# A change to a kernel

A Trainium2 kernel in Tile for eight cores. Each change is traced through the code before it is run; then its result is given, and at the end why.

## The reference

~~~python
import numpy as np
import jax
import jax.numpy as jnp
def _softmax(x, axis=-1):
    return jax.nn.softmax(x, axis=axis)
def _gelu(x):
    return jax.nn.gelu(x, approximate=True)
def _silu(x):
    return jax.nn.silu(x)
def _sigmoid(x):
    return jax.nn.sigmoid(x)
def _layernorm(x, axis=-1, eps=1e-5):
    m = jnp.mean(x, axis=axis, keepdims=True)
    v = jnp.var(x, axis=axis, keepdims=True)
    return (x - m) / jnp.sqrt(v + eps)
def _scatter_add(tgt, idx, src, axis=0):
    return tgt.at[idx].add(src)
def _segment_sum(src, seg, n):
    return jax.ops.segment_sum(src, seg, n)
kernel_name = 'mk_rec_standalone_d1_rec_18f4fe'
def setup_float32(seed: int = 0):
    np.random.seed(seed)
    _w = jnp.asarray
    def _rec_inputs():
        import jax
        import jax.numpy as jnp
        _rk = jax.random.key(0)
        r_inputs = 7.22013e-05 + 1.00017 * jax.random.normal(jax.random.fold_in(_rk, 1), (4096, 32, 64), jnp.float32)
        return r_inputs
    r_inputs = _rec_inputs()
    def _L0_rec_setup():
        import jax, jax.numpy as jnp
        import numpy as np
        key = jax.random.key(0)
        k1, k2 = jax.random.split(key)
        B, F, D = (4096, 32, 64)
        P = F * (F - 1) // 2
        inputs = jax.random.normal(k1, (B, F, D), dtype=jnp.float32)
        W = jax.random.normal(k2, (P, D, D), dtype=jnp.float32) * 0.05
        return {'inputs': inputs, 'W': W}
    _L0_rec_all = _L0_rec_setup()
    _L0_rec_in = {k: v for k, v in _L0_rec_all.items() if k in ('W', )}
    del _L0_rec_all
    return {
        "r_inputs": r_inputs,
        "L0_rec_W": _L0_rec_in["W"],
    }
def reference_float32(r_inputs, L0_rec_W):
    import jax
    import jax.numpy as jnp
    def _L0_rec_ref(inputs, W):
        import jax, jax.numpy as jnp
        import numpy as np
        F = inputs.shape[1]
        idx_i, idx_j = np.triu_indices(F, k=1)
        vi = inputs[:, idx_i, :]
        vj = inputs[:, idx_j, :]
        vidots = jnp.einsum('bpd,pde->bpe', vi, W)
        return vidots * vj
    y = _L0_rec_ref(r_inputs, L0_rec_W)
    return y
def setup_inputs():
    return {k: jnp.asarray(v).astype(jnp.bfloat16) for k, v in setup_float32(0).items()}
def reference(**inputs):
    out = reference_float32(**{k: v.astype(jnp.float32) for k, v in inputs.items()})
    return jax.tree.map(lambda v: v.astype(jnp.bfloat16), out)
~~~

## The kernel

This version passes the check below.

~~~python
from concourse import mybir, masks
import concourse.bass as bass
from concourse.libnrt import PhysicalAddress
from concourse.replica_groups import get_dma_mask_from_physical, logical_to_physical_core_id
Pool = mybir.EngineType.Pool
ORDERED = {mybir.EngineType.PE, mybir.EngineType.DVE, mybir.EngineType.Activation, mybir.EngineType.SP}
MULT = mybir.AluOpType.mult
F, D, NP = 32, 64, 496
GROUP = 1024
NG = 4
CMAX = 32 * D
CBIG = 34 * D
FIRST = (8, 12)
I0 = 23
J0 = I0 + 1
NT = F - I0
LOCAL = (0, 4, 7, 5, 6)
def input_shard_spec():
    return {}
def pair_off(i):
    return sum(F - 1 - q for q in range(i))
def w_off(i):
    return sum(F - 1 - q for q in range(i % 2, i, 2))
def segments(c0, c1):
    out = []
    for i in range(F - 1):
        a, b = pair_off(i) * D, pair_off(i + 1) * D
        lo, hi = max(a, c0), min(b, c1)
        if lo < hi:
            out.append((i, lo, hi))
    return out
def chunk_list(g):
    if g == 0:
        sizes = [(q, q) for q in FIRST] + [(CMAX // D, CBIG // D)] * 13 + [(24, CBIG // D)]
        assert [sum(c) for c in zip(*sizes)] == [pair_off(I0), NP]
    else:
        sizes = [(32, 32)] * 15 + [(16, 16)]
        assert sum(a for a, _ in sizes) == NP
    res, p = [], [0, 0]
    for size in sizes:
        res.append(tuple((a * D, (a + q) * D) for a, q in zip(p, size)))
        p = [a + q for a, q in zip(p, size)]
    return res
def kernel(tc, ins, outs):
    nc = tc.nc
    dt = mybir.dt.bfloat16
    f32 = mybir.dt.float32
    x = ins["r_inputs"][:, :, :].rearrange("b f d -> b (f d)")
    w = ins["L0_rec_W"]
    out = outs[0][:, :, :].rearrange("b q e -> b (q e)")
    with (
        tc.sbuf_pool(name="const", bufs=1) as cpool,
        tc.sbuf_pool(name="xp", bufs=2) as xpool,
        tc.sbuf_pool(name="xt", bufs=1) as xtpool,
        tc.sbuf_pool(name="st", bufs=2) as spool,
        tc.sbuf_pool(name="rb", bufs=3) as rpool,
        tc.psum_pool(name="ps", bufs=3) as ppool,
        tc.psum_pool(name="pt", bufs=2) as tpool,
    ):
        ident = cpool.tile([128, 128], dt, name="ident")
        masks.make_identity(nc, ident[:])
        wsb = cpool.tile([128, 256 * D], dt, name="wsb")
        xs0 = xpool.tile([128, 3, F * D], dt, name="xs")
        xs1 = xpool.tile([128, 3, F * D], dt, name="xs")
        xbuf = {0: xs0, 1: xs1}
        xflat = xs1[:].rearrange("p s c -> p (s c)")
        place = {0: 9, 4: 8, 7: 7, 6: 6, 5: 5}
        xlocal = {b: xflat[:, k * NT * D:(k + 1) * NT * D] for b, k in place.items()}
        act = nc.scalar
        def load_w(i, q0=0, q1=None, eng=nc.sync):
            n = (F - 1 - i if q1 is None else q1) - q0
            po = pair_off(i) + q0
            wo = w_off(i) + q0
            dst = wsb[(i % 2) * 64:(i % 2) * 64 + 64, wo * D:(wo + n) * D]
            eng.dma_start(
                out=dst.rearrange("d (p e) -> d p e", e=D),
                in_=w[po:po + n, :, :].rearrange("p d e -> d p e"),
            )
        act.dma_start(out=xlocal[0], in_=x[0:128, I0 * D:F * D])
        span = pair_off(F - 1) * D - pair_off(I0) * D
        free = w_off(F - 1) * D - 4 * span
        wlocal = wsb[0:64, free - span:free]
        def load_wlocal(i0, i1, eng=nc.sync):
            p0, p1, q = pair_off(i0), pair_off(i1), pair_off(I0)
            eng.dma_start(
                out=wlocal[:, (p0 - q) * D:(p1 - q) * D].rearrange("d (p e) -> d p e", e=D),
                in_=w[p0:p1, :, :].rearrange("p d e -> d p e"),
            )
        load_wlocal(J0, J0 + 2, act)
        pid = nc.partition_id()
        def load_x(g, s, f0=0, f1=F, eng=nc.sync):
            row = g * GROUP + (pid // 2 if s == 0 else pid % 4 + 3 if s == 1 else 7) * 128
            eng.dma_start(out=xbuf[g][:, s, f0 * D:f1 * D], in_=x[bass.ds(row, 128), f0 * D:f1 * D])
        def transpose_x(xs, xT, s, m0, m1, copy=nc.scalar.copy):
            pt = tpool.tile([128, 8 * 128], dt, name="pt")
            for m in range(m0, m1):
                q = m - m0
                nc.tensor.transpose(pt[:, q * 128:(q + 1) * 128], xs[:, s, m * 128:(m + 1) * 128], ident[:])
            copy(xT[:, s, m0 * 128:m1 * 128], pt[:, 0:(m1 - m0) * 128])
        def compute(xs, xT, s, st, sc, c0, c1):
            for i, slo, shi in segments(c0, c1):
                h = (i % 2) * 64
                base = pair_off(i) * D
                for lo in range(slo, shi, 1024):
                    hi = min(lo + 1024, shi)
                    ps = ppool.tile([128, 1024], f32, name="ps")
                    for b in range(lo, hi, 512):
                        e = min(b + 512, hi)
                        wc = w_off(i) * D + b - base
                        nc.tensor.matmul(
                            ps[:, b - lo:e - lo],
                            xT[h:h + 64, s, (i // 2) * 128:(i // 2 + 1) * 128],
                            wsb[h:h + 64, wc:wc + e - b],
                            start=True, stop=True,
                        )
                    xc = (i + 1) * D + lo - base
                    nc.vector.tensor_tensor(
                        st[:, sc + lo - c0:sc + hi - c0], ps[:, 0:hi - lo], xs[:, s, xc:xc + hi - lo], MULT
                    )
        def on(s):
            return tc.If(pid > 0 if s == 0 else (pid + 7) % 8 < 3 if s == 1 else pid == 1)
        def local_transpose(xT, b, i0=I0, i1=F - 1, copy=act.copy):
            pt = tpool.tile([128, 8 * 128], dt, name="pt")
            n = (i1 - i0) * 128
            for q in range(i1 - i0):
                nc.tensor.transpose(pt[0:64, q * 128:(q + 1) * 128], xlocal[b][:, (i0 + q - I0) * D:(i0 + q + 1 - I0) * D], ident[:])
            k = (LOCAL.index(b) * (F - 1 - I0) + i0 - I0) * 128
            copy(xT[:].rearrange("p s c -> p (s c)")[0:64, k:k + n], pt[0:64, 0:n])
        def local_compute(xT, b, dst, banks):
            ps = ppool.tile([128, 1024], f32, name="ps")
            muls = []
            for k, bank in enumerate(banks):
                p = k * 512
                for i in bank:
                    n = (F - 1 - i) * D
                    lc = (pair_off(i) - pair_off(I0)) * D
                    t = (LOCAL.index(b) * (F - 1 - I0) + i - I0) * 128
                    xflatT = xT[:].rearrange("p s c -> p (s c)")
                    nc.tensor.matmul(
                        ps[:, p:p + n], xflatT[0:64, t:t + 128], wlocal[:, lc:lc + n], start=True, stop=True
                    )
                    muls.append((lc, p, (i + 1 - I0) * D, n))
                    p += n
            for lc, p, xc, n in muls:
                nc.vector.tensor_tensor(dst[:, lc:lc + n], ps[:, p:p + n], xlocal[b][:, xc:xc + n], MULT)
        def local_store(b, dst, i0=I0, i1=F - 1):
            c0, c1 = pair_off(i0) * D, pair_off(i1) * D
            lc = pair_off(I0) * D
            nc.sync.dma_start(out=out[b * 128:b * 128 + 128, c0:c1], in_=dst[:, c0 - lc:c1 - lc])
        def receive_tiles():
            near = rpool.tile([128, 3 * CMAX], dt, name="near")
            mid = rpool.tile([128, CBIG + 2 * CMAX], dt, name="mid")
            far = rpool.tile([128, 2 * CBIG], dt, name="far")
            return near, mid, far
        def local_load(b, n=1):
            k = place[b]
            nc.sync.dma_start(
                out=xflat[:, k * NT * D:(k + n) * NT * D].rearrange("p (b c) -> p b c", c=NT * D),
                in_=x[b * 128:(b + n) * 128, I0 * D:F * D].rearrange("(b p) c -> p b c", p=128),
            )
        def local_part(xT, dst):
            b0, b1, b2, b3, b4 = LOCAL
            mid_i = J0 + 2
            banks = (((J0,), (J0 + 1,)), ((J0 + 2,), (J0 + 3,)), ((J0 + 4, J0 + 5, J0 + 6),))
            with tc.If(pid == 0):
                load_wlocal(mid_i, F - 1)
                local_load(b1)
                local_load(b2)
                local_load(b3)
                local_load(b4)
                load_wlocal(I0, J0)
                local_transpose(xT, b0, J0, mid_i, nc.vector.tensor_copy)
                local_transpose(xT, b0, mid_i, F - 1)
                local_compute(xT, b0, dst[b0], banks[0][0:1])
                local_compute(xT, b0, dst[b0], banks[0][1:2])
                local_compute(xT, b0, dst[b0], banks[1])
                local_transpose(xT, b1, I0, mid_i, nc.vector.tensor_copy)
                local_compute(xT, b0, dst[b0], banks[2])
                local_transpose(xT, b1, mid_i, F - 1)
                for b, ahead in ((b1, b2), (b2, b3), (b3, b4), (b4, None)):
                    local_compute(xT, b, dst[b], banks[0])
                    if ahead is not None:
                        local_transpose(xT, ahead, I0, mid_i)
                    local_compute(xT, b, dst[b], banks[1])
                    if ahead is not None:
                        local_transpose(xT, ahead, mid_i, F - 1)
                    local_compute(xT, b, dst[b], banks[2])
                local_transpose(xT, b0, I0, J0)
                for b in LOCAL:
                    local_compute(xT, b, dst[b], ((I0,),))
        with tc.manual_schedule(engines=ORDERED):
            w_done = 1
            rounds = 0
            dst = {}
            plan = {
                0: [(0, J0, J0 + 1), (0, J0 + 1, J0 + 2), (0, J0 + 2, J0 + 4), (0, J0 + 4), "f", (4, J0, J0 + 2), "n0", (4, J0 + 2, J0 + 4), (4, J0 + 4), "m0", "m", "n1", "n2", (7, J0)],
                1: ["f", "n0", "m0", "m", (5, J0), "n1", "n2"],
                2: ["f0", "f1", "n0", (0, I0, J0), (4, I0, J0), (7, I0, J0), (5, I0, J0), (6,), "n1", "n2", "m0", "m1", "m2"],
            }
            for g in range(NG):
                chunks = chunk_list(g)
                xT = xtpool.tile([128, 3, 16 * 128], dt, name="xT")
                xs = xbuf[g]
                if g == 0:
                    fa = FIRST[0] + 1
                    p0, p1 = FIRST[0], sum(FIRST)
                    with on(0):
                        load_x(0, 0, 0, fa)
                        load_w(0, 0, p0)
                        load_w(0, p0, p1)
                        load_x(0, 0, fa, F)
                    dst = {b: wsb[:, free + k * span:free + (k + 1) * span] for k, b in enumerate(LOCAL[1:])}
                    dst[LOCAL[0]] = xflat[:, 0:span]
                    local_part(xT, dst)
                    warm = cpool.tile([128, 1], dt, name="warm")
                    act.copy(warm[:], ident[:, 0:1])
                m_done = 0
                for ci, (few, many) in enumerate(chunks):
                    n, big = few[1] - few[0], many[1] - many[0]
                    start = g == 0 and ci < len(FIRST)
                    st = spool.tile([128, CBIG + 2 * CMAX], dt, name="st")
                    at = (0, CBIG, CBIG + CMAX)
                    last_i = segments(*many)[-1][0]
                    m_want = 1 if g == 0 and ci == 0 else min(16, 4 * (ci + 1))
                    assert m_want > last_i // 2
                    w_want = 1 + ci if start else min(F - 1, max(last_i + 3, 2 * ci + 1))
                    def head(s):
                        if g == 0 and ci == 0 and s:
                            if s == 1:
                                load_x(0, s, 0, fa, act)
                            load_x(0, s, fa if s == 1 else 0, F, act)
                        m = m_done
                        while m < m_want:
                            e = min(m + 8, m_want)
                            transpose_x(xs, xT, s, m, e, nc.vector.tensor_copy if m == 0 and start else act.copy)
                            m = e
                        if g == 0 and s == 0 and ci > 0:
                            for i in range(w_done, w_want):
                                load_w(i, eng=act)
                    def tail(s):
                        if ci == 7 + s and g + 1 < NG:
                            if s == 0 and g > 0:
                                xbuf[g + 1] = xpool.tile([128, 3, F * D], dt, name="xs")
                            load_x(g + 1, s, eng=act)
                    if few == many:
                        for s in range(3):
                            with on(s):
                                head(s)
                                compute(xs, xT, s, st, at[s], *few)
                                tail(s)
                        if g == 0 and ci == 0:
                            with on(0):
                                load_w(0, p1, eng=act)
                    else:
                        with on(0):
                            head(0)
                            tail(0)
                        with tc.If(pid == 1):
                            compute(xs, xT, 0, st, at[0], *few)
                        with tc.If(pid > 1):
                            compute(xs, xT, 0, st, at[0], *many)
                        with tc.If((pid + 7) % 8 < 3):
                            head(1)
                            tail(1)
                            compute(xs, xT, 1, st, at[1], *few)
                        with tc.If(pid == 1):
                            head(2)
                            tail(2)
                            compute(xs, xT, 2, st, at[2], *few)
                    m_done = max(m_done, m_want)
                    w_done = max(w_done, w_want)
                    near, mid, far = receive_tiles()
                    rounds += 1
                    with tc.collective(
                        replica_groups=[list(range(8))], shared_outs=[near[:], mid[:], far[:]], sems=4,
                        alternate_barrier_sems=True, stream=rounds % 2,
                    ) as cc:
                        near_sem, more_sem, mid_sem, far_sem = cc.sems
                        for arm in tc.SwitchCoreId([Pool], n=128):
                            rank = arm.logical % 8
                            base = arm.logical - rank
                            pas = [PhysicalAddress.from_phys(logical_to_physical_core_id(base + r)) for r in range(8)]
                            mask = [get_dma_mask_from_physical(p.phys, pas[0].phys) for p in pas]
                            cnt = [bin(m).count("1") for m in mask]
                            def send(dst, src, sem):
                                cc.remote_dma(dst, src, remote_sem=sem, pid=pas[0].pnc, routing_id=pas[0].rid,
                                              dma_engine_mask=mask[rank])
                            if rank == 0:
                                cc.wait_entry_barrier(synchronizes=[])
                                cc.wait_inc(near_sem, cnt[1], acquire=[near[:, 0:CMAX]])
                                cc.wait_inc(more_sem, 2 * cnt[1], acquire=[near[:, CMAX:]])
                                cc.wait_inc(mid_sem, 2 * (cnt[2] + cnt[3]), acquire=[mid[:]])
                                cc.wait_inc(far_sem, sum(cnt[4:]), acquire=[far[:]])
                            elif rank == 1:
                                for s in range(3):
                                    send(near[:, s * CMAX:s * CMAX + n], st[:, at[s]:at[s] + n],
                                         near_sem if s == 0 else more_sem)
                            elif rank < 4:
                                a = (rank - 2) * 64
                                send(mid[a:a + 64, 0:big], st[a:a + 64, 0:big], mid_sem)
                                m = at[rank - 1]
                                send(mid[:, m:m + n], st[:, at[1]:at[1] + n], mid_sem)
                            else:
                                a = (rank % 2) * 64
                                f = (rank // 2 - 2) * CBIG
                                send(far[a:a + 64, f:f + big], st[a:a + 64, 0:big], far_sem)
                    with tc.If(pid == 0):
                        slots = {
                            "f0": (far, 0, 2, many), "f1": (far, CBIG, 3, many), "n0": (near, 0, 0, few),
                            "m0": (mid, 0, 1, many), "n1": (near, CMAX, 4, few), "n2": (near, 2 * CMAX, 7, few),
                            "m1": (mid, at[1], 5, few), "m2": (mid, at[2], 6, few),
                        }
                        for what in plan.get(rounds - 1, ("f0", "f1", "n0", "n1", "n2", "m0", "m1", "m2")):
                            if what in slots:
                                buf, k, bt, (c0, c1) = slots[what]
                                r0 = g * GROUP + bt * 128
                                parts = 2 if c1 - c0 > CMAX // 2 else 1
                                step = (c1 - c0) // parts
                                for a in range(0, c1 - c0, step):
                                    nc.sync.dma_start(
                                        out=out[r0:r0 + 128, c0 + a:c0 + a + step], in_=buf[:, k + a:k + a + step]
                                    )
                            elif what in ("f", "m"):
                                buf, k, pitch, bt, (c0, c1) = (
                                    (far, 0, CBIG, 2, many) if what == "f" else (mid, at[1], CMAX, 5, few)
                                )
                                nc.sync.dma_start(
                                    out=out[bt * 128:(bt + 2) * 128, c0:c1].rearrange("(b p) c -> p b c", p=128),
                                    in_=buf[:, k:k + 2 * pitch].rearrange("p (b c) -> p b c", c=pitch)[:, :, 0:c1 - c0],
                                )
                            else:
                                local_store(what[0], dst[what[0]], *what[1:])
~~~

## The check

Each version is built for the chip and then run in the instruction-level simulator with its race detector on. The run must end, and the outputs must be finite and agree with the reference within bounds. A version can fail by a data race, a semaphore race, a deadlock, NaN or inf, wrong values, a read of memory that it has not written, or a refusal by the build. The simulator fills memory that was never written with NaN and refuses most reads of bytes that still belong to an earlier tile. Tile gives a tile its slot at its first write; tiles of one tag take their slots in the order in which the code first writes them, while other ready work may be reordered; a deadlock over slots is found when the kernel is built.

## Change 1, to the kernel above

~~~diff
--- before.py
+++ after.py
@@ -223,7 +223,8 @@
                     last_i = segments(*many)[-1][0]
                     m_want = 1 if g == 0 and ci == 0 else min(16, 4 * (ci + 1))
                     assert m_want > last_i // 2
-                    w_want = 1 + ci if start else min(F - 1, max(last_i + 3, 2 * ci + 1))
+                    next_i = segments(*chunks[min(ci + 1, len(chunks) - 1)][1])[-1][0]
+                    w_want = 1 if g == 0 and ci == 0 else min(F - 1, max(next_i + 2, 2 * ci + 1))
                     def head(s):
                         if g == 0 and ci == 0 and s:
                             if s == 1:
@@ -234,9 +235,11 @@
                             e = min(m + 8, m_want)
                             transpose_x(xs, xT, s, m, e, nc.vector.tensor_copy if m == 0 and start else act.copy)
                             m = e
-                        if g == 0 and s == 0 and ci > 0:
-                            for i in range(w_done, w_want):
-                                load_w(i, eng=act)
+                    def want_w():
+                        if ci == 0:
+                            load_w(0, p1, eng=act)
+                        for i in range(w_done, w_want):
+                            load_w(i, eng=act)
                     def tail(s):
                         if ci == 7 + s and g + 1 < NG:
                             if s == 0 and g > 0:
@@ -248,25 +251,28 @@
                                 head(s)
                                 compute(xs, xT, s, st, at[s], *few)
                                 tail(s)
-                        if g == 0 and ci == 0:
+                        if g == 0:
                             with on(0):
-                                load_w(0, p1, eng=act)
+                                want_w()
                     else:
-                        with on(0):
+                        with tc.If(pid == 1):
+                            for s in range(3):
+                                head(s)
+                                compute(xs, xT, s, st, at[s], *few)
+                        with tc.If(pid > 1):
                             head(0)
-                            tail(0)
-                        with tc.If(pid == 1):
-                            compute(xs, xT, 0, st, at[0], *few)
-                        with tc.If(pid > 1):
                             compute(xs, xT, 0, st, at[0], *many)
-                        with tc.If((pid + 7) % 8 < 3):
+                        with tc.If((pid + 6) % 8 < 2):
                             head(1)
-                            tail(1)
                             compute(xs, xT, 1, st, at[1], *few)
-                        with tc.If(pid == 1):
-                            head(2)
-                            tail(2)
-                            compute(xs, xT, 2, st, at[2], *few)
+                        if w_want > w_done or ci == 7:
+                            with on(0):
+                                want_w()
+                                tail(0)
+                        for s in (1, 2):
+                            if ci == 7 + s:
+                                with on(s):
+                                    tail(s)
                     m_done = max(m_done, m_want)
                     w_done = max(w_done, w_want)
                     near, mid, far = receive_tiles()
~~~

### Trace

1. The diff by hunk.
 - Hunk 1: `w_want` now comes from `next_i`, the last field of the next chunk's `many` range. For g 0, ci 0 it stays 1.
 - Hunk 2: the weight loads leave `head` for `want_w()`, which also issues `load_w(0, p1, eng=act)` at ci 0. Touches `wsb` and the Activation DMA queue.
 - Hunk 3, equal chunks: `want_w()` runs after the three computes when g is 0.
 - Hunk 3, unequal chunks: the If blocks are regrouped as pid 1 (all s), pid > 1 (s 0), `(pid + 6) % 8 < 2` (s 1), then loads and tails.

2. Chunk arithmetic for g = 0. `pair_off(23)`: 31+30+...+9 = 496 − 36 = 460. `few` sizes: 8 + 12 + 13·32 + 24 = 460. `many` sizes: 8 + 12 + 14·34 = 496. The constants hold. Chunks 0 and 1 are equal: (0..8), (8..20). Chunks 2 to 15 differ. `few == many` compares tuples, so chunk 2 (20..52 against 20..54) takes the else branch.

3. Weights at ci 0. `w_want` = 1, `w_done` = 1, so the loop is empty and only `load_w(0, p1)` runs, with p1 = 20: pairs 20..31 of field 0. `load_w(0,0,8)` and `load_w(0,8,20)` were issued before. The old code did the same load at the same place. Chunk 1 uses pairs 8..19 only, covered.

4. Weights at ci 1. next chunk is 2, `many` 20..54. Field 0 ends at 31, field 1 spans 31..60, so `next_i` = 1. `w_want` = min(31, max(3, 3)) = 3. `want_w` loads fields 1 and 2 after the computes of chunk 1. Chunk 2 needs fields 0 and 1: both written. Previously `w_want` at ci 1 was 2, loading field 1 in the head. No gap.

5. Middle and late trips: is each chunk's last field loaded before its compute? At ci the target is `next_i + 2`, so fields through `next_i + 1` are present for chunk ci+1. ci 2: chunk 3 is 54..88; field 2 spans 60..89, `next_i` = 2, so `w_want` = max(4, 5) = 5. ci 14: chunk 15 is 462..496, `next_i` = 30, so `w_want` = 31. At ci 15 the index is clamped to 15, giving 31. So every field 0..30 is loaded before chunk 15. The guard `if w_want > w_done or ci == 7` skips only empty loops.

6. For g > 0, is `want_w` ever run with work or with ci 0? For g > 0 all chunks are equal, `if g == 0` guards it, so no. `w_done` is already 31. The variable p1 is set at g 0. `w_done` is read by the closure when called, before the update line. Closes.

7. Core 0 and the weight buffer. `on(0)` is `pid > 0`, so `want_w` never writes core 0's `wsb`, where `wlocal` and `dst` live. On other cores `wsb` fields occupy their own columns per parity: `w_off` for odd i sums 31−q over q = 1, 3, ..., i−2, and total for even: 31+29+...+1 = 256 pairs, the width 256·D. Field 30 at w_off 255, one pair: fits. Odd: 240 in total. No overlap.

8. The transposes. In the else branch pid 1 calls `head(s)` for s 0..2, pid > 1 calls `head(0)`, and pids with `(pid + 6) % 8 < 2` call `head(1)`. Values: pid 2 → 0, pid 3 → 1, pid 1 → 7, pid 0 → 6. So pids 2, 3. The old set `(pid + 7) % 8 < 3` gave 1, 2, 3. Pid 1 is now in its own block, so coverage is equal. `m_done` is updated after all blocks, so each head sees the same range. Chunk 2: `m_want` = 12, `m_done` = 8 after ci 1 (min(16, 8)), so m 8..12. Chunk 3: 12..16. Then none. Chunk 2 needs last_i//2 = 0. Covered.

9. `head(s)` with a closed load: the block under `g == 0 and ci == 0 and s` is at ci 0 only, unchanged.

10. How much does pid 1 compute? `*few` for all s, as before. The sends of rank 1 use `n` = few width at `at[s]`; rank 2, 3 send `big` from `st[a:a+64, 0:big]` and n from `at[1]`. Pids 2, 3 compute `many` for s 0 and `few` for s 1. Rank > 3 compute `many` for s 0. All source bytes written. Widest `at[2] + n` = 34·64 + 2·2048 = 6272 = the tile's width.

11. Does computing `many` need an xT field not transposed? `assert m_want > last_i // 2` uses `many`; ci 2: last_i 1; ci 15: 30//2 = 15 < 16. Good.

12. The tails. Old order at ci 7: `tail(0)` under on(0), `load_x(1, 0)` to xs1. Now `if w_want > w_done or ci == 7` reaches on(0) with `tail(0)` at ci 7. At ci 8 s 1, at ci 9 s 2, each under `on(s)`, `(pid + 7) % 8 < 3` and `pid == 1`. `tail` checks `ci == 7 + s and g + 1 < NG`, true. For s 0 and g 0 no new pool tile is drawn, as g > 0 is required. If `tail(0)` is called at another ci it does nothing. The cores and the trips are equal to before.

13. Slots and deadlock. `st` has bufs 2, `ps` 3, `pt` 2. The first write of `st` now is inside `tc.If(pid == 1)` as before, or the next If. In the old code the first `pt` preceded `st`. Tiles of one tag take their slots in the order in which the code first writes them; `ps` and `pt` are released by their readers in the same block. PSUM: 1024 f32 = 4 KiB, 2 banks × 3 = 6, and pt 1024 bf16 = 2 KiB, 1 bank × 2 = 2: 8 banks, unchanged. Here `ps` and `pt`, allocated and released within an If, pose no cycle.

14. Does xT, written in separate Ifs, count as unwritten on some path? `head(0)` under pid == 1 and again under pid > 1 write the same xT columns; only one runs per core. Dependencies traced across exclusive arms add waits on instructions inside skipped blocks; the old code had the same shape for `st` between pid 1 and pid > 1, and Tile treats an If as a discrete unit.

15. Could an early weight load race with a matmul? `load_w` of field i writes columns no earlier matmul reads; the next chunk's matmuls are in later Ifs and get the DMA wait through Tile's tracking of `wsb`. The wait crosses from the on(0) block to pid == 1 and pid > 1 blocks, as the ci 0 load of `p1` onward already crosses. Deferred loads sit on the Activation queue, an ordered engine, and wait on no semaphore of the collective.

16. Do weight loads issue before the collective in a way that alters `cc`? The sends run on Pool only, with `SwitchCoreId([Pool])`. Receivers' waits and counts in `cc.wait_inc` are untouched, as are `near`, `mid`, `far`. Stored widths use `few` and `many` as before.

17. Weighing. Every weight field is loaded at least one chunk ahead; every transpose and every compute falls on the same set of cores; tails fire once at ci 7, 8, 9. The riskiest new access is the chunk 2 matmul of field 1, now fed by a load issued at the end of chunk 1 through `w_want` = max(1 + 2, 3) = 3, which closes it. The forecast is a pass, with a small remainder for Tile's handling of the regrouped blocks.

Verdict before the run: it passes the check (chance of passing: 86 in 100).

### Result

The version passed the check.

## Why change 1 passed

A near version read memory that it had not written, or went out of bounds:

~~~text
concourse.bass_interp.WorkerFailure: Worker process crashed during simulation: 3 (exit code 1), 5 (exit code 1), 7 (exit code 1), 8 (exit code 1)
Worker 3 raised RuntimeError: Attempt to read data for sbuf tensor wsb_120 (id: 7) accessed memory that's uninitialized
(The other workers' errors are in this exception's `raised`, and on stderr.)
~~~

From that version to this one:

~~~diff
--- before.py
+++ after.py
@@ -224,5 +224,6 @@
                     m_want = 1 if g == 0 and ci == 0 else min(16, 4 * (ci + 1))
                     assert m_want > last_i // 2
-                    w_want = 1 if g == 0 and ci == 0 else min(F - 1, max(last_i + 3, 2 * ci + 2))
+                    next_i = segments(*chunks[min(ci + 1, len(chunks) - 1)][1])[-1][0]
+                    w_want = 1 if g == 0 and ci == 0 else min(F - 1, max(next_i + 2, 2 * ci + 1))
                     def head(s):
                         if g == 0 and ci == 0 and s:
~~~

The change moves the weight loads that `head` issued to the end of a chunk, so the loads of one chunk must already cover the next chunk's fields. The tightest place is the last: `many` of chunk 15 is 462..496 and reaches field 30, seven fields past chunk 14's last field, 23.

The line that keeps it right is `next_i = segments(*chunks[min(ci + 1, len(chunks) - 1)][1])[-1][0]`. At ci 14 it gives 30, so `w_want` is min(31, max(32, 29)) = 31 and `want_w()` loads field 30 before chunk 15's matmuls.

The near version had `max(last_i + 3, 2 * ci + 2)`. At ci 14 that is max(26, 30) = 30: fields 0 to 29 only. Field 30 came in chunk 15's own `want_w()`, after the computes. The matmul then read `wsb` columns that had not been written, which the message names: "sbuf tensor wsb_120 ... uninitialized". The message does not name the chunk; recounting every earlier chunk finds no other gap, so chunk 15 is the place. Cores with pid above 1 run `many`; pid 1 runs `few`, 436..460, which ends at field 22 and does not need field 30.

The rule is the code's own order, write before read, as the message reports it. The pass itself shows nothing about a chip.

The trace in hindsight. The forecast was right. Step 5 decided it: at ci 14 `next_i` is 30 and `w_want` is 31, so field 30 is loaded before chunk 15.

Step 4 is false in "field 1 spans 31..60": `pair_off(2)` is 61, so it is 31..61. Step 5 is false in "field 2 spans 60..89": it is 61..90. Neither changes `next_i`, which stays 1 for chunk 2 and 2 for chunk 3. Step 7 is too broad in placing `dst` in `wsb`: `dst[LOCAL[0]]` is a view of `xs1`, through `xflat[:, 0:span]`. `want_w` writes neither on core 0, so the conclusion stands.

Step 17 put the greatest risk at chunk 2; the near run's fault lies at chunk 15, and the near formula gave 4 at ci 1, enough for chunk 2. The result settles in the simulator the doubts of steps 14 and 15 on the regrouped blocks and the waits between them.

To carry over. When loads move from before a chunk's compute to after it, check the load count against the next chunk's last index on every trip, above all the last one, where the triangular fields are shortest and one chunk spans many of them.
